# Rebalancing of evacuation and routing work across VectorE, ScalarE and GpSimd, with a reordered schedule around early expert fetches and the kernel tail

A Trainium2 kernel in Tile, reviewed for correctness before it was run.

## The reference

~~~python
import numpy as np
import jax
import jax.numpy as jnp
def _softmax(x, axis=-1):
    return jax.nn.softmax(x, axis=axis)
def _gelu(x):
    return jax.nn.gelu(x, approximate=True)
def _silu(x):
    return jax.nn.silu(x)
def _sigmoid(x):
    return jax.nn.sigmoid(x)
def _layernorm(x, axis=-1, eps=1e-05):
    m = jnp.mean(x, axis=axis, keepdims=True)
    v = jnp.var(x, axis=axis, keepdims=True)
    return (x - m) / jnp.sqrt(v + eps)
def _scatter_add(tgt, idx, src, axis=0):
    return tgt.at[idx].add(src)
def _segment_sum(src, seg, n):
    return jax.ops.segment_sum(src, seg, n)
kernel_name = 'mk_flamingo_gated_d1_seqx_r4_1268f4'
def setup_inputs(seed: int=0):
    np.random.seed(seed)
    _w = jnp.asarray
    def _rec_inputs():
        import jax
        import jax.numpy as jnp
        _rk = jax.random.key(seed)
        x = 0.002226 + 0.9996 * jax.random.normal(jax.random.fold_in(_rk, 1), (32, 112, 256), jnp.float32)
        _lenS = 112 - jax.random.randint(jax.random.fold_in(_rk, 7), (32,), 0, max(1, 112 // 4) + 1, jnp.int32)
        _lenS2 = 375 - jax.random.randint(jax.random.fold_in(_rk, 8), (32,), 0, max(1, 375 // 4) + 1, jnp.int32)
        _ctx_1024P = jax.random.normal(jax.random.fold_in(_rk, 11), (32, 16, 256), jnp.float32)
        _ctx_1024c = jax.random.dirichlet(jax.random.fold_in(_rk, 511), 0.3 * jnp.ones((16,), jnp.float32), (32, 375))
        _ctx_1024t = jnp.einsum('bsk,bkd->bsd', _ctx_1024c, _ctx_1024P)
        _ctx_1024t = _ctx_1024t * jax.lax.rsqrt(jnp.mean(jnp.square(_ctx_1024t)) + 1e-12) * 0.953939
        ctx_1024 = -0.000125008 + 0.999885 * (_ctx_1024t + 0.3 * jax.random.normal(jax.random.fold_in(_rk, 611), (32, 375, 256), jnp.float32))
        _g = jax.random.normal(jax.random.fold_in(_rk, 9001), (2, 1), jnp.float32)
        _g = jnp.sign(_g) * jnp.maximum(jnp.abs(_g), 1.0) + (_g == 0) * 1.0
        g_xattn = _g[0]
        g_ffn = _g[1]
        return (x, ctx_1024, g_xattn, g_ffn)
    x, ctx_1024, g_xattn, g_ffn = _rec_inputs()
    def _L0_xattn_setup():
        import jax, jax.numpy as jnp
        import numpy as np
        EPS = 1e-05
        def layer_norm(x, g, b):
            mu = jnp.mean(x, axis=-1, keepdims=True)
            var = jnp.var(x, axis=-1, keepdims=True)
            return (x - mu) * jax.lax.rsqrt(var + EPS) * g + b
        key = jax.random.key(seed)
        ks = jax.random.split(key, 8)
        dim, heads, dim_head = (256, 16, 64)
        inner = heads * dim_head
        b, n, m = (8, 1024, 64)
        s = dim ** (-0.5)
        return {'x': jax.random.normal(ks[0], (b, n, dim), jnp.float32), 'latents': jax.random.normal(ks[1], (b, m, dim), jnp.float32), 'ln_m_g': jnp.ones((dim,), jnp.float32), 'ln_m_b': jnp.zeros((dim,), jnp.float32), 'ln_l_g': jnp.ones((dim,), jnp.float32), 'ln_l_b': jnp.zeros((dim,), jnp.float32), 'Wq': jax.random.normal(ks[2], (dim, inner), jnp.float32) * s, 'Wkv': jax.random.normal(ks[3], (dim, 2 * inner), jnp.float32) * s, 'Wout': jax.random.normal(ks[4], (inner, dim), jnp.float32) * s}
    _L0_xattn_all = _L0_xattn_setup()
    _L0_xattn_in = {k: v for k, v in _L0_xattn_all.items() if k in ('ln_m_g', 'ln_m_b', 'ln_l_g', 'ln_l_b', 'Wq', 'Wkv', 'Wout')}
    del _L0_xattn_all
    def _L0_ffn_setup():
        import jax, jax.numpy as jnp
        import numpy as np
        TOP_K = 2
        key = jax.random.key(seed)
        ks = jax.random.split(key, 6)
        B, S, D, F, E = (2, 512, 256, 1024, 8)
        sd = 1.0 / np.sqrt(D)
        sf = 1.0 / np.sqrt(F)
        return {'x': jax.random.normal(ks[0], (B, S, D), jnp.float32), 'gate_w': jax.random.normal(ks[1], (D, E), jnp.float32) * sd, 'w1': jax.random.normal(ks[2], (E, D, F), jnp.float32) * sd, 'b1': jax.random.normal(ks[3], (E, F), jnp.float32) * 0.01, 'w2': jax.random.normal(ks[4], (E, F, D), jnp.float32) * sf, 'b2': jax.random.normal(ks[5], (E, D), jnp.float32) * 0.01}
    _L0_ffn_all = _L0_ffn_setup()
    _L0_ffn_in = {k: v for k, v in _L0_ffn_all.items() if k in ('gate_w', 'w1', 'b1', 'w2', 'b2')}
    del _L0_ffn_all
    return {'x': x, 'ctx_1024': ctx_1024, 'g_xattn': g_xattn, 'g_ffn': g_ffn, 'L0_xattn_ln_m_g': _L0_xattn_in['ln_m_g'], 'L0_xattn_ln_m_b': _L0_xattn_in['ln_m_b'], 'L0_xattn_ln_l_g': _L0_xattn_in['ln_l_g'], 'L0_xattn_ln_l_b': _L0_xattn_in['ln_l_b'], 'L0_xattn_Wq': _L0_xattn_in['Wq'], 'L0_xattn_Wkv': _L0_xattn_in['Wkv'], 'L0_xattn_Wout': _L0_xattn_in['Wout'], 'L0_ffn_gate_w': _L0_ffn_in['gate_w'], 'L0_ffn_w1': _L0_ffn_in['w1'], 'L0_ffn_b1': _L0_ffn_in['b1'], 'L0_ffn_w2': _L0_ffn_in['w2'], 'L0_ffn_b2': _L0_ffn_in['b2']}
def reference(x, ctx_1024, g_xattn, g_ffn, L0_xattn_ln_m_g, L0_xattn_ln_m_b, L0_xattn_ln_l_g, L0_xattn_ln_l_b, L0_xattn_Wq, L0_xattn_Wkv, L0_xattn_Wout, L0_ffn_gate_w, L0_ffn_w1, L0_ffn_b1, L0_ffn_w2, L0_ffn_b2):
    import jax
    import jax.numpy as jnp
    def _L0_xattn_ref(x, latents, ln_m_g, ln_m_b, ln_l_g, ln_l_b, Wq, Wkv, Wout):
        import jax, jax.numpy as jnp
        import numpy as np
        EPS = 1e-05
        def layer_norm(x, g, b):
            mu = jnp.mean(x, axis=-1, keepdims=True)
            var = jnp.var(x, axis=-1, keepdims=True)
            return (x - mu) * jax.lax.rsqrt(var + EPS) * g + b
        heads, dim_head = (16, 64)
        scale = dim_head ** (-0.5)
        x = layer_norm(x, ln_m_g, ln_m_b)
        lat = layer_norm(latents, ln_l_g, ln_l_b)
        b, m, _ = lat.shape
        q = lat @ Wq
        kv_input = jnp.concatenate([x, lat], axis=1)
        kv = kv_input @ Wkv
        k, v = jnp.split(kv, 2, axis=-1)
        def split_heads(t):
            return t.reshape(t.shape[0], t.shape[1], heads, dim_head).transpose(0, 2, 1, 3)
        q, k, v = (split_heads(q), split_heads(k), split_heads(v))
        dots = jnp.einsum('bhid,bhjd->bhij', q, k) * scale
        attn = jax.nn.softmax(dots, axis=-1)
        out = jnp.einsum('bhij,bhjd->bhid', attn, v)
        out = out.transpose(0, 2, 1, 3).reshape(b, m, heads * dim_head)
        return out @ Wout
    def _L0_ffn_ref(x, gate_w, w1, b1, w2, b2):
        import jax, jax.numpy as jnp
        import numpy as np
        TOP_K = 2
        B, S, D = x.shape
        T = B * S
        xf = x.reshape(T, D)
        gate_scores = jax.nn.softmax(xf @ gate_w, axis=-1)
        topk_scores, topk_idx = jax.lax.top_k(gate_scores, TOP_K)
        topk_scores = topk_scores / jnp.sum(topk_scores, axis=-1, keepdims=True)
        h = jax.nn.gelu(jnp.einsum('td,edf->etf', xf, w1) + b1[:, None, :], approximate=False)
        y = jnp.einsum('etf,efd->etd', h, w2) + b2[:, None, :]
        tok = jnp.arange(T)
        y_sel = y[topk_idx.T, tok[None, :]]
        out = jnp.einsum('kt,ktd->td', topk_scores.T, y_sel)
        return out.reshape(B, S, D)
    x = x + jnp.tanh(g_xattn[0]) * _L0_xattn_ref(ctx_1024, _layernorm(x, axis=-1), L0_xattn_ln_m_g, L0_xattn_ln_m_b, L0_xattn_ln_l_g, L0_xattn_ln_l_b, L0_xattn_Wq, L0_xattn_Wkv, L0_xattn_Wout)
    x = x + jnp.tanh(g_ffn[0]) * _L0_ffn_ref(_layernorm(x, axis=-1), L0_ffn_gate_w, L0_ffn_w1, L0_ffn_b1, L0_ffn_w2, L0_ffn_b2)
    return x
_drawn_inputs = setup_inputs
def setup_inputs(seed=0):
    import zlib
    import numpy as np
    out = dict(_drawn_inputs(seed))
    spreads = {'L0_xattn_ln_m_g': (1.0, 0.2),
     'L0_xattn_ln_m_b': (0.0, 0.1),
     'L0_xattn_ln_l_g': (1.0, 0.2),
     'L0_xattn_ln_l_b': (0.0, 0.1)}
    factors = {'L0_ffn_b1': 8.0, 'L0_ffn_b2': 8.0}
    for name, (base, spread) in spreads.items():
        noise = np.random.default_rng([zlib.crc32(name.encode()), seed]).standard_normal(out[name].shape)
        drawn = base * np.exp(spread * noise) if base else spread * noise
        out[name] = jnp.asarray(drawn.astype(out[name].dtype))
    for name, factor in factors.items():
        out[name] = (out[name] * factor).astype(out[name].dtype)
    return out
~~~

## The kernel before

This version passed the check below.

Parts that the change does not touch are left out, as marked.

~~~python
from contextlib import ExitStack
import concourse.bass as bass
import concourse.tile as tile
from concourse import mybir
from concourse.masks import make_identity
from concourse._compat import with_exitstack
F32 = mybir.dt.float32
I32 = mybir.dt.int32
AF = mybir.ActivationFunctionType
ALU = mybir.AluOpType
AX = mybir.AxisListType
ET = mybir.EngineType
PSUM = bass.MemoryType.PSUM
EPS = 1e-5
HEADS = 16
DH = 64
BIG = 3.0e38
@with_exitstack
def kernel_body(
    ctx: ExitStack,
    tc: tile.TileContext,
    x: bass.AP,
# ... lines 23 to 38 left out
):
    nc = tc.nc
    P = 128
    B, S, D = x.shape
    SC = lat_ctx.shape[1]
    INNER = wq.shape[1]
    E, _, FF = w1.shape
    KD = D // P
    NF = FF // P
    NP = HEADS // 2
    CC = 3
    CP = SC // CC
    NK = SC + S
    T = B * S
    CAP = T
    PADS = E * CAP
    NSLOT = 2 * T // P + E - 1
    NE = 6
    NB = 3
    SURE = NSLOT - 3
    AHEAD = 4
    C = D + 4
    TS = T // P
    SB = P // 16
# ... lines 63 to 67 left out
    NCK = 4
    KC = (NK + NCK - 1) // NCK
    NKP = NCK * KC
# ... lines 71 to 73 left out
    NG = NP // 2
    outf = out.rearrange("b s d -> (b s) d")
    xf = x.rearrange("b s d -> (b s) d")
    const = ctx.enter_context(tc.tile_pool(name="const", bufs=1))
    dram = ctx.enter_context(tc.tile_pool(name="dram", bufs=1, space=bass.MemoryType.DRAM))
    xg = dram.tile([E * CAP + P, C], F32, name="xg")
    b1d = dram.tile([E, P, NF], F32, name="b1d")
    gwd = dram.tile([E, D], F32, name="gwd")
    ident = const.tile([P, P], F32, name="ident")
    make_identity(nc, ident)
    nhalf = const.tile([P, 4], F32, name="nhalf")
    nc.gpsimd.memset(nhalf, -0.5)
    rank = const.tile([P, E], F32, name="rank")
    for e in range(E):
        nc.gpsimd.memset(rank[:, e : e + 1], float(E - e))
    eoff = const.tile([P, E], F32, name="eoff")
    for e in range(E):
        nc.gpsimd.memset(eoff[:, e : e + 1], float(e * CAP))
    ones = const.tile([P, P], F32, name="ones")
    nc.gpsimd.memset(ones, 1.0)
    before = const.tile([P, P], F32, name="before")
# ... lines 95 to 104 left out
    tok = const.tile([P, TS], I32, name="tok")
    nc.gpsimd.iota(tok, pattern=[[P, TS]], base=0, channel_multiplier=1)
    pad = const.tile([P, C], F32, name="pad")
# ... lines 108 to 111 left out
    tokf = const.tile([P, 2], F32, name="tokf")
    nc.vector.tensor_copy(tokf, tok[:, :2])
    row = const.tile([P, 1], F32, name="row")
# ... lines 115 to 117 left out
    sums = {
        tag: [const.tile([P, E + 4], F32, name=f"sums{tag}_{n}") for n in range(4)] for tag in "ab"
# ... lines 120 to 123 left out
    lg = const.tile([P, TS, E], F32, name="lg")
    macc = const.tile([P, E], F32, name="macc")
    nc.gpsimd.memset(macc, 0.0)
    tg = const.tile([P, 3], F32, name="tg")
    gw_sb = const.tile([P, E, D], F32, name="gw_sb")
    lnT = const.tile([P, 4 * KD], F32, name="lnT")
    b1T = const.tile([P, E * NF], F32, name="b1T")
# ... lines 131 to 134 left out
    if True:
        at = ctx
        mp = at.enter_context(tc.tile_pool(name="map", bufs=1))
        wp = at.enter_context(tc.tile_pool(name="wattn", bufs=1))
        small = at.enter_context(tc.tile_pool(name="small", bufs=3))
        proj = at.enter_context(tc.tile_pool(name="proj", bufs=2))
        rows = at.enter_context(tc.tile_pool(name="rows", bufs=2))
        rt = at.enter_context(tc.tile_pool(name="rt", bufs=2))
        soft = at.enter_context(tc.tile_pool(name="soft", bufs=2))
        ps_m = at.enter_context(tc.tile_pool(name="ps_m", bufs=4, space=PSUM))
        ps_s = at.enter_context(tc.tile_pool(name="ps_s", bufs=2, space=PSUM))
        ends, soon = ExitStack(), ExitStack()
        kvp = ends.enter_context(tc.tile_pool(name="kvp", bufs=2))
        qk = ends.enter_context(tc.tile_pool(name="qk", bufs=2))
        wkvp = ends.enter_context(tc.tile_pool(name="wkvp", bufs=1))
        io = soon.enter_context(tc.tile_pool(name="io", bufs=3, side="right"))
        wqp = soon.enter_context(tc.tile_pool(name="wqp", bufs=1, side="right"))
        lnrows = wqp.tile([4 * KD, P], F32, name="lnrows")
        b1rows = wqp.tile([E * NF, P], F32, name="b1rows")
        slot = wqp.tile([P, P], F32, name="slot")
# ... lines 155 to 161 left out
        wq_sb = wqp.tile([P, KD, INNER], F32, name="wq_sb")
        half = INNER // 2
        w11, w12, w22, s1, s2, s3, s4 = (
            wkvp.tile([P, 2, half], F32, name=f"wkv_{n}")
            for n in ("11", "12", "22", "s1", "s2", "s3", "s4")
        )
        wo_sb = wp.tile([P, NP, D], F32, name="wo_sb")
# ... lines 169 to 173 left out
        def load(b):
            xin[b] = io.tile([S, 1, D], F32, tag="xin", name=f"xin_{b}", bufs=4)
            nc.sync.dma_start(xin[b][:, 0, :], x[b])
            cin[b] = io.tile([CP, CC, D], F32, tag="cin", name=f"cin_{b}")
            rows = lat_ctx[b].rearrange("(p c) d -> p c d", c=CC)
            for lo, hi in ((0, S), (S, CP)):
                nc.sync.dma_start(cin[b][lo:hi], rows[lo:hi])
        def stat(st, mv, c, src):
            nc.vector.bn_stats(st[:, c, :], src)
            nc.vector.bn_aggr(mv[:, c, :], st[:, c, :])
        def ln_parts(b):
            st = small.tile([CP, CC + 1, 6], F32, tag="stc", name=f"stc_{b}")
            mv = small.tile([CP, CC + 1, 2], F32, tag="mvc", name=f"mvc_{b}")
            rs = small.tile([CP, CC + 1], F32, tag="rsc", name=f"rsc_{b}")
# ... lines 188 to 190 left out
            def roots():
                gp = nc.gpsimd
                ve = small.tile([CP, CC + 1], F32, tag="vec", name=f"vec_{b}")
# ... lines 194 to 198 left out
                if b > 1:
                    shift[b] = small.tile([CP, CC + 1], F32, tag="sh", name=f"sh_{b}")
                    for r, c in ((slice(CP), slice(CC)), (slice(S), slice(CC, CC + 1))):
                        gp.tensor_scalar(ve[r, c], mv[r, c, 0], -1.0, None, ALU.mult)
                        gp.tensor_tensor(shift[b][r, c], ve[r, c], rs[r, c], ALU.mult)
            def apply(dst, src, rows, c, r):
                if b > 1:
                    nc.scalar.activation(
# ... lines 207 to 216 left out
            def latents_apply():
                lat[b] = io.tile([S, 1, D], F32, tag="lat", name=f"lat_{b}", bufs=2)
# ... lines 219 to 224 left out
        def turn(b, k, eng=None):
            if b % 2 == 0 and k == 0:
                kvT[b // 2] = kvp.tile([P, KD, 2, NKP], F32, tag="kvT", name=f"kvT_{b}")
                nc.gpsimd.memset(kvT[b // 2][:, :, :, NK:], 0.0)
            ps = ps_m.tile([P, 512], F32, tag="m", name=f"ps_turn_{b}_{k}")
# ... lines 230 to 244 left out
        def q_unit(g, i):
            qT[g, i] = qk.tile([P, 2, S], F32, tag="qT", name=f"qT_{g}_{i}", bufs=6)
            ps = ps_m.tile([P, 2, S], F32, tag="m", name=f"ps_q_{g}_{i}")
# ... lines 248 to 262 left out
        def input_sums(g):
            (a0, b0), (a1, b1) = ([kvT[g][:, k, u, :] for u in range(2)] for k in range(KD))
            tT[g] = kvp.tile([P, 4, NKP], F32, tag="tT", name=f"tT_{g}")
# ... lines 266 to 270 left out
        def k_plain(b, i):
            ps = ps_m.tile([P, 512], F32, tag="m", name=f"ps_k_{b}_{i}")
# ... lines 273 to 281 left out
            kT[b, i] = qk.tile([P, NK], F32, tag="kT", name=f"kT_{b}_{i}", bufs=6)
            nc.scalar.copy(kT[b, i], ps[:, :NK])
        def seven(kv, j):
# ... lines 285 to 289 left out
            def new(at, n):
                if kv == 0:
                    if n is None:
                        v[at] = qk.tile([P, NK], F32, tag="tmpk", name=f"tmpk_{j}", bufs=1)
                    else:
                        v[at] = kT[n] = qk.tile(
                            [P, NK], F32, tag="kT", name=f"kT_{n[0]}_{n[1]}", bufs=6
                        )
                elif n is None:
                    v[at] = qk.tile([KC, NCK, P], F32, tag="tmpv", name=f"tmpv_{j}", bufs=1)
                else:
                    v[at] = vv[j][:, :, n[0] - a, n[1] // NG, :]
            def product(n, w, x):
                if kv == 0:
                    ps = ps_m.tile([P, 512], F32, tag="m", name=f"ps_k_{j}_{n}")[:, :NK]
                    nc.tensor.matmul(
                        ps, lhsT=w[:, 0, i * P : (i + 1) * P], rhs=x[:, :NK], start=True, stop=True
                    )
                else:
                    ps = ps_m.tile([KC, NCK, P], F32, tag="m", name=f"ps_v_{j}_{n}")
                    for c in range(NCK):
                        nc.tensor.matmul(
                            ps[:, c, :],
                            lhsT=x[:, c * KC : (c + 1) * KC],
                            rhs=w[:, 1, i * P : (i + 1) * P],
                            start=True,
                            stop=True,
                        )
                return ps
            def add(o, l, r):
                nc.gpsimd.tensor_tensor(v[o], v[l], v[r], ALU.add)
            def p1():
                if kv == 1:
                    vv[j] = proj.tile([KC, NCK, 2, 2, P], F32, tag="vv", name=f"vv_{j}")
                new("11", (a, i))
                nc.scalar.copy(v["11"], product(1, w11, a0))
            def p6():
                new("t", None)
                nc.scalar.copy(v["t"], product(6, s2, t2))
                add("t", "11", "t")
            def p7():
                new("21", (a, i + NG))
                nc.scalar.copy(v["21"], product(7, s3, t3))
                add("21", "t", "21")
            def p5():
                new("22", (b, i + NG))
                nc.scalar.copy(v["22"], product(5, s1, t1))
                new("12", (b, i))
                add("12", "t", "22")
                add("22", "21", "22")
            def last(at, n, w, x):
                nc.vector.tensor_tensor(v[at], product(n, w, x), v[at], ALU.add)
            return (
                [p1, p6, p7, p5],
                [
# ... lines 345 to 348 left out
            )
        pss, nmx, ex, sm, exT = {}, {}, {}, {}, {}
        exs = [[const.tile([S, 2, NKP], F32, name=f"ex_{n}_{p}") for p in range(2)] for n in range(2)]
        for n in range(2):
            for p in range(2):
                nc.gpsimd.memset(exs[n][p][:, :, NK:], 0.0)
        def heads_of(n):
            g, m = divmod(n, 2 * NG)
            return 2 * g + m % 2, (m // 2, m // 2 + NG)
        def scores(n):
            b, pairs = heads_of(n)
            for i in pairs:
                ps = ps_s.tile([S, 2, 512], F32, tag="s", name=f"ps_s_{b}_{i}")
# ... lines 362 to 371 left out
            for i in pairs:
                nmx[b, i] = soft.tile([S, 2], F32, tag="nmx", name=f"nmx_{b}_{i}", bufs=4)
# ... lines 374 to 376 left out
        def exps(n, p):
# ... lines 378 to 380 left out
            sm[b, i] = soft.tile([S, 2], F32, tag="sm", name=f"sm_{b}_{i}", bufs=4)
# ... lines 382 to 390 left out
        def norm(n, p):
            b, i = heads_of(n)[0], heads_of(n)[1][p]
            rc = soft.tile([S, 2], F32, tag="rc", name=f"rc_{b}_{i}", bufs=4)
# ... lines 394 to 396 left out
        def turn_attn(n, h):
            b, i, j = heads_of(n)[0], heads_of(n)[1][h // 2], h % 2
            ps = ps_m.tile([KC, NCK, S], F32, tag="m", name=f"ps_t_{b}_{i}_{j}")
            for c in range(NCK):
                nc.tensor.transpose(
                    ps[:, c, :], ex[b, i][:, j, c * KC : (c + 1) * KC], ident[:S, :S]
                )
            exT[b, i, j] = soft.tile([KC, NCK, S], F32, tag="exT", name=f"exT_{b}_{i}_{j}", bufs=9)
            nc.vector.tensor_copy(exT[b, i, j], ps)
        def attend(j):
            g, i = divmod(j, NG)
            ps = ps_m.tile([P, 2, 2 * S], F32, tag="m", name=f"ps_o_{j}")
            for r in range(2):
                for x in range(2):
                    for c, (_, m) in enumerate(keys):
                        for y in range(2):
                            nc.tensor.matmul(
                                ps[y * DH : (y + 1) * DH, r, x * S : (x + 1) * S],
                                lhsT=vv[j][:m, c, x, r, y * DH : (y + 1) * DH],
                                rhs=exT[2 * g + x, i + r * NG, y][:m, c, :],
                                start=(c == 0),
                                stop=(c == NCK - 1),
                            )
            t, end = 2 * g * S, 2 * (g + 1) * S
            while t < end:
                slab, at = divmod(t, P)
                n = min(P - at, end - t)
                if slab not in outT:
                    outT[slab] = soft.tile([P, NP, P], F32, tag="outT", name=f"outT_{slab}", bufs=3)
                o = t - 2 * g * S
                nc.scalar.copy(outT[slab][:, i::NG, at : at + n], ps[:, :, o : o + n])
                t += n
        xr, sel, topv = {}, {}, {}
        ps_p, rsx, mvx, x1 = {}, {}, {}, {}
        def load_slab(i):
            x1[i] = rows.tile([P, D], F32, tag="x1", name=f"x1_{i}")
            nc.sync.dma_start(x1[i], xf[i * P : (i + 1) * P, :])
        def project(i):
            g, j = group[i]
            if j == 0:
                xr[g] = rows.tile([P, groups[g], 2, C], F32, tag="xr", name=f"xr_{g}")
                nc.gpsimd.memset(xr[g][:, :, :, D + 2 :], 0.0)
            ps_p[i] = ps_m.tile([P, D], F32, tag="m", name=f"ps_p_{i}")
# ... lines 440 to 448 left out
        def residual(i):
# ... lines 450 to 453 left out
            st = small.tile([P, 1, 6], F32, tag="stx", name=f"stx_{i}")
            mvx[i] = small.tile([P, 1, 2], F32, tag="mvx", name=f"mvx_{i}")
            stat(st, mvx[i], 0, x1[i])
            def root():
                ve = small.tile([P, 1], F32, tag="vex", name=f"vex_{i}")
                nc.gpsimd.tensor_scalar(ve, mvx[i][:, 0, 1:2], EPS, None, ALU.add)
                rsx[i] = small.tile([P, 1], F32, tag="rsx", name=f"rsx_{i}")
                nc.gpsimd.tensor_tensor(rsx[i], ve, nhalf[:, :1], ALU.pow)
            soon_.append(root)
        def normed(i):
            g, j = group[i]
            nc.vector.tensor_scalar(
                xr[g][:, j, 0, :D], x1[i], mvx[i][:, 0, 0:1], rsx[i], ALU.subtract, ALU.mult
            )
            soon_.append(lambda: nc.gpsimd.tensor_copy(xr[g][:, j, 1, :D], xr[g][:, j, 0, :D]))
        def logits_of(i, lo, hi):
            g, j = group[i]
            for e in range(lo, hi):
                junk = rt.tile([P, D], F32, tag="junk", name=f"junk_{i}_{e}", bufs=1)
                nc.vector.tensor_tensor_reduce(
                    junk,
                    xr[g][:, j, 0, :D],
                    gw_sb[:, e, :],
                    1.0,
                    0.0,
                    ALU.mult,
                    ALU.add,
                    lg[:, i, e : e + 1],
                )
        def over_e(v):
            return v.unsqueeze(2).to_broadcast([P, v.shape[1], E])
        def over_b(v, n):
            return v.unsqueeze(1).to_broadcast([P, n, E])
        def first_largest(src, n, g, found):
            mx = rt.tile([P, src.shape[1]], F32, tag=f"mx{n}", name=f"mx{n}_{g}")
            at = rt.tile([P, src.shape[1], E], F32, tag=f"sel{n}", name=f"sel{n}_{g}")
            top = rt.tile([P, src.shape[1]], F32, tag=f"top{n}", name=f"top{n}_{g}")
            found[f"m{n}"], found[f"s{n}"] = mx, at
            def largest():
                nc.vector.tensor_reduce(mx, src, AX.X, ALU.max)
                nc.vector.tensor_tensor(at, src, over_e(mx), ALU.is_equal)
            def where_first():
                nc.vector.tensor_tensor(at, at, over_b(rank, src.shape[1]), ALU.mult)
                nc.vector.tensor_reduce(top, at, AX.X, ALU.max)
            def first():
                nc.vector.tensor_tensor(at, at, over_e(top), ALU.is_equal)
            return [largest, where_first, first]
        def route_parts(g):
            RG, b0 = groups[g], begin[g]
            logits = lg[:, b0 : b0 + RG, :]
            v = {}
            def new(tag, shape, dtype=F32):
                v[tag] = rt.tile(shape, dtype, tag=tag, name=f"{tag}_{g}")
                return v[tag]
            choice = first_largest(logits, 1, g, v)
            new("rest", [P, RG, E])
            choice += first_largest(v["rest"], 2, g, v)
            first, second = choice[2], choice[5]
            def rest():
                first()
                nc.vector.scalar_tensor_tensor(
                    v["rest"], v["s1"], -BIG, logits, ALU.mult, ALU.add
                )
            def apart():
                second()
                th = new("th", [P, RG])
                nc.vector.tensor_tensor(th, v["m1"], v["m2"], ALU.subtract)
            choice[2], choice[5] = rest, apart
            def both():
                nc.scalar.activation(v["th"], v["th"], AF.Tanh, scale=0.5)
                nc.vector.tensor_tensor(new("both", [P, RG, E]), v["s1"], v["s2"], ALU.add)
                nc.vector.tensor_copy(new("had", [P, RG, E])[:, 0, :], macc)
            def counts():
                both, had = v["both"], v["had"]
                for j in range(1, RG):
                    nc.vector.tensor_tensor(
                        had[:, j, :], had[:, j - 1, :], both[:, j - 1, :], ALU.add
                    )
                nc.vector.tensor_tensor(macc, had[:, RG - 1, :], both[:, RG - 1, :], ALU.add)
            def places():
                ps = ps_m.tile([P, RG, E], F32, tag="m", name=f"ps_pos_{g}")
                v["ps"] = ps
                nc.tensor.matmul(
                    ps, lhsT=before, rhs=v["both"], start=True, stop=False
                )
                nc.tensor.matmul(ps, lhsT=ones, rhs=v["had"], start=False, stop=True)
            def gates():
                place = new("place", [P, RG, E])
                nc.vector.tensor_tensor(place, v["ps"], over_b(eoff, RG), ALU.add)
                if g == 0:
                    strangers()
                half = new("half", [P, RG])
                nc.vector.tensor_scalar(half, v["th"], tg[:, 2:3], None, ALU.mult)
                nc.vector.tensor_scalar(xr[g][:, :, 0, D], half, tg[:, 2:3], None, ALU.add)
                nc.vector.tensor_scalar(
                    xr[g][:, :, 1, D], half, -1.0, tg[:, 2:3], ALU.mult, ALU.add
                )
                for k in range(2):
                    soon_.append(
                        lambda k=k: nc.gpsimd.tensor_copy(
                            xr[g][:, :, k, D + 1].bitcast(I32), tok[:, b0 : b0 + RG]
                        )
                    )
            def slots_of():
                place = v["place"]
                slot = new("slot", [P, 2, RG])
                for k, s in enumerate((v["s1"], v["s2"])):
                    nc.vector.tensor_tensor(s, s, place, ALU.mult)
                    nc.vector.tensor_reduce(slot[:, k, :], s, AX.X, ALU.add)
                sloti = new("sloti", [P, 2, RG], I32)
                nc.vector.tensor_copy(sloti, slot)
                for j in range(RG):
                    for k in range(2):
                        outgoing.append(
                            lambda j=j, k=k: nc.gpsimd.indirect_dma_start(
                                out=xg[:, :],
                                out_offset=bass.IndirectOffsetOnAxis(
                                    ap=sloti[:, k, j : j + 1], axis=0
                                ),
                                in_=xr[g][:, j, k, :],
                                in_offset=None,
                            )
                        )
            def strangers():
                far = new("far", [P, 2, E])
                nc.vector.tensor_tensor(
                    far, tokf.unsqueeze(2).to_broadcast([P, 2, E]), v["ps"][:, :2, :], ALU.subtract
                )
                nc.vector.scalar_tensor_tensor(
                    far, v["both"][:, :2, :], float(T), far, ALU.mult, ALU.add
                )
            def stranger_hits(j, e):
                v["hit"] = rt.tile([P, 2, P], F32, tag="hit", name=f"hit_{j}_{e}", bufs=1)
                nc.vector.tensor_tensor(
                    v["hit"],
                    slot.unsqueeze(1).to_broadcast([P, 2, P]),
                    v["far"][:, j, e : e + 2].unsqueeze(2).to_broadcast([P, 2, P]),
                    ALU.is_equal,
                )
            def stranger_ids(j, e):
                if j == 0 and e == 0:
                    new("one", [P, E])
                ps = ps_m.tile([P, 2], F32, tag="m", name=f"ps_ids_{j}_{e}")
                for n in range(2):
                    nc.tensor.matmul(
                        ps[:, n : n + 1],
                        lhsT=v["hit"][:, n, :],
                        rhs=tokf[:, j : j + 1],
                        start=True,
                        stop=True,
                    )
                at = v["one"][:, e : e + 2]
                if j == 0:
                    nc.vector.tensor_copy(at, ps)
                else:
                    nc.vector.tensor_tensor(at, ps, at, ALU.add)
            def strangers_out():
                idi = new("idi", [P, E], I32)
                nc.vector.tensor_copy(idi, v["one"])
                nc.sync.dma_start(
                    xg[:PADS, D + 1 : D + 2].rearrange("(e p) o -> p e o", p=CAP)[:P].bitcast(I32),
                    idi.unsqueeze(2),
                )
            parts = choice + [both, counts, places, gates, slots_of]
            return parts, (stranger_hits, stranger_ids, strangers_out)
        def counted():
            ps = ps_m.tile([P, E], F32, tag="m", name=f"ps_count_{nc.next_id()}")
            nc.tensor.matmul(ps, lhsT=ones, rhs=macc, start=True, stop=True)
            return ps
        def whole_blocks(tag, rows_, less, up):
            whole = mp.tile([P, E], I32, name=f"whole{tag}")
            if less is None:
                nc.vector.tensor_scalar(whole, rows_, up, None, ALU.add)
            else:
                nc.vector.scalar_tensor_tensor(whole, rows_, up, less, ALU.add, ALU.subtract)
            nc.vector.tensor_single_scalar(whole, whole, -P, op=ALU.bitwise_and)
            size = sums[tag][0]
            nc.vector.tensor_copy(size[:, 4:], whole)
            for n in range(3):
                src, dst = sums[tag][n : n + 2]
                nc.vector.tensor_tensor(
                    dst[:, 4:], src[:, 4:], src[:, 4 - (1 << n) : E + 4 - (1 << n)], ALU.add
                )
            return size[:, 4:], sums[tag][3][:, 3:]
        def located(tag, first, start, last):
            begun = mp.tile([P, E], F32, name=f"begun{tag}")
            where = mp.tile([P, 4], F32, name=f"where{tag}")
            one = mp.tile([P, 1], F32, name=f"one{tag}")
            nc.vector.tensor_scalar(begun, first[:, :E], row, None, ALU.is_le)
            nc.vector.tensor_reduce(where[:, 0:1], begun, AX.X, ALU.add)
            nc.vector.tensor_tensor(
                begun[:, : E - 1], begun[:, : E - 1], begun[:, 1:], ALU.subtract
            )
            step = mp.tile([P, E], F32, name=f"step{tag}")
# ... lines 648 to 666 left out
            wherei = mp.tile([P, 4], I32, name=f"wherei{tag}")
# ... lines 668 to 670 left out
        def locate_early():
            full, first = whole_blocks("a", found.pop("ps"), None, 0.0)
            taken = mp.tile([P, E], F32, name="taken")
# ... lines 674 to 679 left out
            found["start"] = mp.tile([P, E], F32, name="start")
# ... lines 681 to 684 left out
            last = found["last"] = mp.tile([P, 1], F32, name="last")
            begun = mp.tile([P, E], F32, name="begunl")
# ... lines 687 to 697 left out
        def weight_buffers(pool, n):
            weights_of.append(
                (
                    pool.tile([P, KD, FF], F32, name=f"w1_{n}"),
                    pool.tile([P, NF], F32, name=f"b1_{n}"),
                    pool.tile([P, NF, D], F32, name=f"w2_{n}"),
                    pool.tile([P, D], F32, name=f"b2_{n}"),
# ... lines 705 to 716 left out
        def fetch_rows(t):
            r = number(t, 1, PADS)
            i, new = (t - NE) % (AHEAD + 1 + NE), AHEAD + 1
            if t < NE or i >= new:
                xs[t] = found["early"].tile([P, C], F32, tag="xs", name=f"xs_{t}", bufs=NE)
            else:
                xs[t] = found["rows"].tile([P, C], F32, tag="xs", name=f"xs_{t}", bufs=new)
            nc.sync.dma_start(xs[t], xg[bass.ds(r, P), :])
        def fetch_weights(t):
            e = number(t, 0, E - 1)
            new = {"cond": number(t, 2, 1)} if t >= NB else {}
# ... lines 728 to 735 left out
        def turn_rows(t, copy=None):
            ps = ps_m.tile([P, KD, P], F32, tag="m", name=f"ps_x_{t}")
            for k in range(KD):
                nc.tensor.transpose(ps[:, k, :], xs[t][:, k * P : (k + 1) * P], ident)
            xsT[t] = found["tiles" if t > 0 else "early"].tile(
# ... lines 741 to 743 left out
        def hidden(t, lo=0, hi=NF):
            w1t, b1t, _, _ = weights_of[t % NB]
            if lo == 0:
                hid[t] = found["tiles"].tile([P, NF, P], F32, tag="h", name=f"h_{t}")
            for f in range(lo, hi):
                ps = ps_m.tile([P, P], F32, tag="m", name=f"ps_h_{t}_{f}")
# ... lines 750 to 758 left out
        def second(t):
            w2t = weights_of[t % NB][2]
            psy[t] = ps_s.tile([P, D], F32, tag="s", name=f"ps_y_{t}")
# ... lines 762 to 769 left out
        def biased(t):
            ys[t] = found["tiles"].tile([P, D], F32, tag="y", name=f"y_{t}")
# ... lines 772 to 786 left out
        def others(ends):
            ends.close()
            more = ctx.enter_context(tc.tile_pool(name="wexp2", bufs=1))
            found["rows"] = ctx.enter_context(tc.tile_pool(name="rows2", bufs=1))
            found["tiles"] = ctx.enter_context(tc.tile_pool(name="tiles", bufs=2))
# ... lines 792 to 800 left out
        for n, v in enumerate((ln_m_g, ln_m_b, ln_l_g, ln_l_b)):
            nc.scalar.dma_start(
                lnrows[n * KD : (n + 1) * KD, :], v.rearrange("(k p) -> k p", p=P)
            )
        def key_value_weights(eng, kv, lo, hi):
            for w, k, h in ((w11, 0, 0), (s3, 0, 1), (w12, 1, 0), (w22, 1, 1)):
                c = kv * INNER + h * half
                eng.dma_start(w[:, kv, lo:hi], wkv[k * P : (k + 1) * P, c + lo : c + hi])
        def query_weights(eng, lo, hi):
            for h in range(2):
                c = slice(h * half + lo, h * half + hi)
# ... lines 812 to 829 left out
        (f0, t0), (f1, t1), (ln_now, then[2]) = (ln_parts(b) for b in range(3))
        def do(parts):
            for part in parts:
                part()
        def now():
            while soon_:
                soon_.pop(0)()
        def idle(w):
            ps = ps_m.tile([P, 4, P], F32, tag="m", name=f"ps_idle_{w}")
# ... lines 839 to 842 left out
        ps = ps_m.tile([P, 4 * KD], F32, tag="m", name="ps_ln")
# ... lines 844 to 879 left out
        def b1_turned():
            ps = ps_m.tile([P, E * NF], F32, tag="m", name="ps_b1")
# ... lines 882 to 886 left out
        LAST = B * NG
# ... lines 888 to 890 left out
        for n in range(LAST):
# ... lines 892 to 929 left out
            if nb < B:
# ... lines 931 to 937 left out
                if m == 4:
                    for h, part in enumerate(input_sums(g + 1)):
                        dve[h].append(part)
                if m in (6, 7) and nb + 2 < B or n == 1:
                    u = m - 4 if m > 1 else 1
                    ln_now, then[nb + u] = ln_parts(nb + u)
                    for h in range(4):
                        dve[h].append(ln_now[h])
            if n == 1:
                nc.scalar.activation(tg[:, :2], tg[:, :2], AF.Tanh)
                nc.scalar.mul(tg[:, 2:3], tg[:, 1:2], 0.5)
            if n == 3:
                dve[2].append(b1_turned)
            for u in range(2):
                i = ended(2 * g - 2 + u) if g > 0 else None
                if m == 6 + u and ended(2 * g + u) is not None:
                    load_slab(ended(2 * g + u))
                if i is None:
                    continue
                if m == 0:
                    pe[2 + 2 * u].append(lambda i=i: project(i))
                if m == u:
                    dve[3 - 3 * u].append(lambda i=i: residual(i))
                if m == 2 + 2 * u:
                    dve[0].append(lambda i=i: normed(i))
                    for h in range(1, 4):
                        dve[h].append(lambda h=h, i=i: logits_of(i, 2 * h - 2, 2 * h))
                if m == 3 + 2 * u:
                    dve[0].append(lambda i=i: logits_of(i, 6, 8))
                    if group[i][1] == groups[group[i][0]] - 1:
                        r, (hits, ids, ids_out) = route_parts(group[i][0])
                        extra = [[], []] + [[part] for part in r[:10]]
                        if group[i][0] == 0:
                            at = [(j, e) for j in range(2) for e in range(0, E, 2)]
                            for k in range(len(at) + 1):
                                extra.append([lambda p=p: ids(*p) for p in at[k - 1 : k] if k > 0])
                                extra[-1] += [lambda p=p: hits(*p) for p in at[k : k + 1]]
                            extra.append([ids_out])
                        extra.append(r[10:])
            if n == LAST - 8:
                pe[0].append(lambda: found.update(ps=counted()))
                early = locate_early()
                dve[1].append(lambda: next(early))
            if n == LAST - 7:
                for h in range(3):
                    dve[h].append(lambda: next(early))
            if n == LAST - 6:
                soon.close()
                weight_buffers(ctx.enter_context(tc.tile_pool(name="wexp", bufs=1, side="right")), 0)
                found["early"] = ctx.enter_context(tc.tile_pool(name="early", bufs=1, side="right"))
                for t in range(NE):
                    fetch_rows(t)
                fetch_weights(0)
            if n == LAST - 3:
                pe[4].append(lambda: turn_rows(0))
            if n == LAST - 2:
                pe[0] += [lambda: others(ends), lambda: hidden(0, 0, 1)]
                pe[1] += [lambda: hidden(0, 1, 3)]
                pe[2] += [lambda: hidden(0, 3, 5)]
                pe[3].append(lambda: hidden(0, 5, 7))
                pe[4] += [lambda: hidden(0, 7, 8), lambda: turn_rows(1, nc.scalar.copy)]
            if n == LAST - 1:
                for h in range(4):
                    pe[h].append(lambda h=h: hidden(1, 2 * h, 2 * h + 2))
                pe[4].append(lambda: turn_rows(2, nc.scalar.copy))
            if n > 0 and n % 2 == 0:
                attend(n // 2 - 1)
            more = n + 1 < LAST
            if more:
                scores(n + 1)
                exps(n + 1, 0)
            for h in range(5):
                for unit in slots[h] + pe[h]:
                    unit()
                if h == 4:
                    break
                turn_attn(n, h)
                then_ = soon_[:]
                del soon_[:]
                do(then_)
                for part in dve[h]:
                    part()
                if outgoing:
                    outgoing.pop(0)()
                if extra:
                    do(extra.pop(0))
                if more and h == 0:
                    exps(n + 1, 1)
                if more and h in (1, 3):
                    norm(n + 1, h // 2)
        i, g = TS - 2, len(groups) - 1
        while extra:
            do(extra.pop(0))
        now()
        do(outgoing)
        del outgoing[:]
        attend(LAST // 2 - 1)
        hidden(2, 0, 2)
        for u in range(2):
            project(i + u)
        residual(i)
        now()
        second(0)
        residual(i + 1)
        now()
        normed(i)
        now()
        logits_of(i, 0, 4)
        hidden(2, 2, 8)
        normed(i + 1)
        now()
        logits_of(i, 4, E)
        biased(0)
        fetch_weights(3)
        logits_of(i + 1, 0, E)
        turn_rows(3, nc.scalar.copy)
        r, _ = route_parts(g)
        do(r[:7])
        second(1)
        fetch_weights(4)
        r[7]()
        second(2)
        fetch_weights(5)
        r[8]()
        found["ps"] = counted()
        r[9]()
        now()
        r[10]()
        do(outgoing)
        locate_late()
        combine(0)
        combine(1)
        for t in range(NE, NE + AHEAD):
            fetch_rows(t)
        hidden(3)
        turn_rows(4)
        combine(2)
        def run(begin, end, follow):
            for t in range(begin, end):
                hidden(t)
                if t + 1 < end:
                    turn_rows(t + 1)
                if t > begin or follow:
                    second(t - 1)
                    combine(t - 1)
                if NE <= t < end - AHEAD:
                    fetch_rows(t + AHEAD)
                if follow and t + 2 < end:
                    fetch_weights(t + 2)
            second(end - 1)
            combine(end - 1)
        run(4, SURE, True)
        order.close()
        more = number(SURE, 3, 1, (ET.SP, ET.PE, ET.DVE, ET.Activation, ET.Pool))
        with tc.If(more):
            for t in range(SURE, NSLOT):
                fetch_rows(t)
# ... lines 1095 to 1097 left out
_INS = [
# ... lines 1099 to 1103 left out
_OUTS = [((32, 112, 256), "float32")]
def kernel(**inputs):
# ... lines 1106 to 1112 left out
    for name in _INS:
        a = _np.ascontiguousarray(inputs[name])
        arrays[f"in_{name}_dram"] = a
        args.append(nc.dram_tensor(f"in_{name}_dram", a.shape, _mybir.dt.from_np(a.dtype), kind="ExternalInput").ap())
    for i, (shape, dtype) in enumerate(_OUTS):
        dt = _mybir.dt.from_np(_np.dtype(dtype))
        args.append(nc.dram_tensor(f"out_{i}_dram", shape, dt, kind="ExternalOutput").ap())
# ... lines 1120 to 1125 left out
~~~

## The change

The change fuses the PSUM evacuation of products 6 and 7 of the seven-product projection with the additions that follow, and sends one of every four attention transposes through ScalarE. Most small routing operations move from VectorE to GpSimd, and routing is cut into thirteen shorter stages that alternate between the engines, while the last group stays on VectorE. Softmax normalisation is issued earlier in each step and the early row fetches one step later. In the tail, the bias of blocks 1 and 2 is added before their weight buffers are refilled.

~~~diff
--- before.py
+++ after.py
@@ -324,14 +324,12 @@
                 new("11", (a, i))
                 nc.scalar.copy(v["11"], product(1, w11, a0))
             def p6():
                 new("t", None)
-                nc.scalar.copy(v["t"], product(6, s2, t2))
-                add("t", "11", "t")
+                nc.vector.tensor_tensor(v["t"], product(6, s2, t2), v["11"], ALU.add)
             def p7():
                 new("21", (a, i + NG))
-                nc.scalar.copy(v["21"], product(7, s3, t3))
-                add("21", "t", "21")
+                nc.vector.tensor_tensor(v["21"], product(7, s3, t3), v["t"], ALU.add)
             def p5():
                 new("22", (b, i + NG))
                 nc.scalar.copy(v["22"], product(5, s1, t1))
                 new("12", (b, i))
@@ -401,9 +399,9 @@
                 nc.tensor.transpose(
                     ps[:, c, :], ex[b, i][:, j, c * KC : (c + 1) * KC], ident[:S, :S]
                 )
             exT[b, i, j] = soft.tile([KC, NCK, S], F32, tag="exT", name=f"exT_{b}_{i}_{j}", bufs=9)
-            nc.vector.tensor_copy(exT[b, i, j], ps)
+            (nc.scalar.copy if h == 2 else nc.vector.tensor_copy)(exT[b, i, j], ps)
         def attend(j):
             g, i = divmod(j, NG)
             ps = ps_m.tile([P, 2, 2 * S], F32, tag="m", name=f"ps_o_{j}")
             for r in range(2):
@@ -483,83 +481,64 @@
         def over_e(v):
             return v.unsqueeze(2).to_broadcast([P, v.shape[1], E])
         def over_b(v, n):
             return v.unsqueeze(1).to_broadcast([P, n, E])
-        def first_largest(src, n, g, found):
-            mx = rt.tile([P, src.shape[1]], F32, tag=f"mx{n}", name=f"mx{n}_{g}")
-            at = rt.tile([P, src.shape[1], E], F32, tag=f"sel{n}", name=f"sel{n}_{g}")
-            top = rt.tile([P, src.shape[1]], F32, tag=f"top{n}", name=f"top{n}_{g}")
-            found[f"m{n}"], found[f"s{n}"] = mx, at
-            def largest():
-                nc.vector.tensor_reduce(mx, src, AX.X, ALU.max)
-                nc.vector.tensor_tensor(at, src, over_e(mx), ALU.is_equal)
-            def where_first():
-                nc.vector.tensor_tensor(at, at, over_b(rank, src.shape[1]), ALU.mult)
-                nc.vector.tensor_reduce(top, at, AX.X, ALU.max)
-            def first():
-                nc.vector.tensor_tensor(at, at, over_e(top), ALU.is_equal)
-            return [largest, where_first, first]
-        def route_parts(g):
+        def route_parts(g, eng):
             RG, b0 = groups[g], begin[g]
             logits = lg[:, b0 : b0 + RG, :]
             v = {}
             def new(tag, shape, dtype=F32):
                 v[tag] = rt.tile(shape, dtype, tag=tag, name=f"{tag}_{g}")
                 return v[tag]
-            choice = first_largest(logits, 1, g, v)
-            new("rest", [P, RG, E])
-            choice += first_largest(v["rest"], 2, g, v)
-            first, second = choice[2], choice[5]
+            def largest(n, src):
+                nc.vector.tensor_reduce(new(f"m{n}", [P, RG]), src, AX.X, ALU.max)
+            def equal(n, src):
+                at = new(f"s{n}", [P, RG, E])
+                nc.vector.tensor_tensor(at, src, over_e(v[f"m{n}"]), ALU.is_equal)
+                eng.tensor_tensor(at, at, over_b(rank, RG), ALU.mult)
+            def first(n):
+                nc.vector.tensor_reduce(new(f"top{n}", [P, RG]), v[f"s{n}"], AX.X, ALU.max)
             def rest():
-                first()
-                nc.vector.scalar_tensor_tensor(
-                    v["rest"], v["s1"], -BIG, logits, ALU.mult, ALU.add
-                )
+                nc.vector.tensor_tensor(v["s1"], v["s1"], over_e(v["top1"]), ALU.is_equal)
+                eng.tensor_scalar(new("rest", [P, RG, E]), v["s1"], -BIG, None, ALU.mult)
+                eng.tensor_tensor(v["rest"], v["rest"], logits, ALU.add)
             def apart():
-                second()
-                th = new("th", [P, RG])
-                nc.vector.tensor_tensor(th, v["m1"], v["m2"], ALU.subtract)
-            choice[2], choice[5] = rest, apart
-            def both():
+                nc.vector.tensor_tensor(v["s2"], v["s2"], over_e(v["top2"]), ALU.is_equal)
+                eng.tensor_tensor(new("th", [P, RG]), v["m1"], v["m2"], ALU.subtract)
+                eng.tensor_tensor(new("both", [P, RG, E]), v["s1"], v["s2"], ALU.add)
+            def counts():
+                both, had = v["both"], new("had", [P, RG, E])
+                eng.tensor_copy(had[:, 0, :], macc)
+                for j in range(1, RG):
+                    eng.tensor_tensor(had[:, j, :], had[:, j - 1, :], both[:, j - 1, :], ALU.add)
+                eng.tensor_tensor(macc, had[:, RG - 1, :], both[:, RG - 1, :], ALU.add)
+            def places():
                 nc.scalar.activation(v["th"], v["th"], AF.Tanh, scale=0.5)
-                nc.vector.tensor_tensor(new("both", [P, RG, E]), v["s1"], v["s2"], ALU.add)
-                nc.vector.tensor_copy(new("had", [P, RG, E])[:, 0, :], macc)
-            def counts():
-                both, had = v["both"], v["had"]
-                for j in range(1, RG):
-                    nc.vector.tensor_tensor(
-                        had[:, j, :], had[:, j - 1, :], both[:, j - 1, :], ALU.add
-                    )
-                nc.vector.tensor_tensor(macc, had[:, RG - 1, :], both[:, RG - 1, :], ALU.add)
-            def places():
                 ps = ps_m.tile([P, RG, E], F32, tag="m", name=f"ps_pos_{g}")
                 v["ps"] = ps
-                nc.tensor.matmul(
-                    ps, lhsT=before, rhs=v["both"], start=True, stop=False
-                )
+                nc.tensor.matmul(ps, lhsT=before, rhs=v["both"], start=True, stop=False)
                 nc.tensor.matmul(ps, lhsT=ones, rhs=v["had"], start=False, stop=True)
             def gates():
                 place = new("place", [P, RG, E])
                 nc.vector.tensor_tensor(place, v["ps"], over_b(eoff, RG), ALU.add)
                 if g == 0:
                     strangers()
                 half = new("half", [P, RG])
-                nc.vector.tensor_scalar(half, v["th"], tg[:, 2:3], None, ALU.mult)
-                nc.vector.tensor_scalar(xr[g][:, :, 0, D], half, tg[:, 2:3], None, ALU.add)
-                nc.vector.tensor_scalar(
+                eng.tensor_scalar(half, v["th"], tg[:, 2:3], None, ALU.mult)
+                eng.tensor_scalar(xr[g][:, :, 0, D], half, tg[:, 2:3], None, ALU.add)
+                eng.tensor_scalar(
                     xr[g][:, :, 1, D], half, -1.0, tg[:, 2:3], ALU.mult, ALU.add
                 )
                 for k in range(2):
-                    soon_.append(
-                        lambda k=k: nc.gpsimd.tensor_copy(
-                            xr[g][:, :, k, D + 1].bitcast(I32), tok[:, b0 : b0 + RG]
-                        )
+                    nc.gpsimd.tensor_copy(
+                        xr[g][:, :, k, D + 1].bitcast(I32), tok[:, b0 : b0 + RG]
                     )
             def slots_of():
-                place = v["place"]
+                for s in (v["s1"], v["s2"]):
+                    eng.tensor_tensor(s, s, v["place"], ALU.mult)
+            def out_to():
                 slot = new("slot", [P, 2, RG])
                 for k, s in enumerate((v["s1"], v["s2"])):
-                    nc.vector.tensor_tensor(s, s, place, ALU.mult)
                     nc.vector.tensor_reduce(slot[:, k, :], s, AX.X, ALU.add)
                 sloti = new("sloti", [P, 2, RG], I32)
                 nc.vector.tensor_copy(sloti, slot)
                 for j in range(RG):
@@ -613,9 +592,23 @@
                 nc.sync.dma_start(
                     xg[:PADS, D + 1 : D + 2].rearrange("(e p) o -> p e o", p=CAP)[:P].bitcast(I32),
                     idi.unsqueeze(2),
                 )
-            parts = choice + [both, counts, places, gates, slots_of]
+            parts = [
+                lambda: largest(1, logits),
+                lambda: equal(1, logits),
+                lambda: first(1),
+                rest,
+                lambda: largest(2, v["rest"]),
+                lambda: equal(2, v["rest"]),
+                lambda: first(2),
+                apart,
+                counts,
+                places,
+                gates,
+                slots_of,
+                out_to,
+            ]
             return parts, (stranger_hits, stranger_ids, strangers_out)
         def counted():
             ps = ps_m.tile([P, E], F32, tag="m", name=f"ps_count_{nc.next_id()}")
             nc.tensor.matmul(ps, lhsT=ones, rhs=macc, start=True, stop=True)
@@ -964,17 +957,17 @@
                         dve[h].append(lambda h=h, i=i: logits_of(i, 2 * h - 2, 2 * h))
                 if m == 3 + 2 * u:
                     dve[0].append(lambda i=i: logits_of(i, 6, 8))
                     if group[i][1] == groups[group[i][0]] - 1:
-                        r, (hits, ids, ids_out) = route_parts(group[i][0])
-                        extra = [[], []] + [[part] for part in r[:10]]
+                        r, (hits, ids, ids_out) = route_parts(group[i][0], nc.gpsimd)
+                        extra = [[part] for part in r[:11]]
                         if group[i][0] == 0:
                             at = [(j, e) for j in range(2) for e in range(0, E, 2)]
                             for k in range(len(at) + 1):
                                 extra.append([lambda p=p: ids(*p) for p in at[k - 1 : k] if k > 0])
                                 extra[-1] += [lambda p=p: hits(*p) for p in at[k : k + 1]]
                             extra.append([ids_out])
-                        extra.append(r[10:])
+                        extra += [[part] for part in r[11:]]
             if n == LAST - 8:
                 pe[0].append(lambda: found.update(ps=counted()))
                 early = locate_early()
                 dve[1].append(lambda: next(early))
@@ -984,16 +977,17 @@
             if n == LAST - 6:
                 soon.close()
                 weight_buffers(ctx.enter_context(tc.tile_pool(name="wexp", bufs=1, side="right")), 0)
                 found["early"] = ctx.enter_context(tc.tile_pool(name="early", bufs=1, side="right"))
+                fetch_weights(0)
+            if n == LAST - 5:
                 for t in range(NE):
                     fetch_rows(t)
-                fetch_weights(0)
             if n == LAST - 3:
                 pe[4].append(lambda: turn_rows(0))
             if n == LAST - 2:
-                pe[0] += [lambda: others(ends), lambda: hidden(0, 0, 1)]
-                pe[1] += [lambda: hidden(0, 1, 3)]
+                pe[0].append(lambda: others(ends))
+                pe[1] += [lambda: hidden(0, 0, 3)]
                 pe[2] += [lambda: hidden(0, 3, 5)]
                 pe[3].append(lambda: hidden(0, 5, 7))
                 pe[4] += [lambda: hidden(0, 7, 8), lambda: turn_rows(1, nc.scalar.copy)]
             if n == LAST - 1:
@@ -1011,8 +1005,10 @@
                     unit()
                 if h == 4:
                     break
                 turn_attn(n, h)
+                if more and h in (1, 3):
+                    norm(n + 1, h // 2)
                 then_ = soon_[:]
                 del soon_[:]
                 do(then_)
                 for part in dve[h]:
@@ -1022,10 +1018,8 @@
                 if extra:
                     do(extra.pop(0))
                 if more and h == 0:
                     exps(n + 1, 1)
-                if more and h in (1, 3):
-                    norm(n + 1, h // 2)
         i, g = TS - 2, len(groups) - 1
         while extra:
             do(extra.pop(0))
         now()
@@ -1050,20 +1044,20 @@
         biased(0)
         fetch_weights(3)
         logits_of(i + 1, 0, E)
         turn_rows(3, nc.scalar.copy)
-        r, _ = route_parts(g)
-        do(r[:7])
+        r, _ = route_parts(g, nc.vector)
+        do(r[:8])
         second(1)
+        biased(1)
         fetch_weights(4)
-        r[7]()
+        r[8]()
         second(2)
+        biased(2)
         fetch_weights(5)
-        r[8]()
+        r[9]()
         found["ps"] = counted()
-        r[9]()
-        now()
-        r[10]()
+        do(r[10:])
         do(outgoing)
         locate_late()
         combine(0)
         combine(1)
~~~

## The check

The check is the build for the chip, then a run in the instruction-level simulator with its race detector on. The run must end, and the outputs must be finite and agree with the reference within bounds. The ways it can end:

A. it passes
B. a data race: two accesses to the same memory (SBUF, PSUM or DRAM) that nothing orders, a PSUM bank conflict among them
C. a semaphore race: a wait that different increments can meet, or an increment or clear that is not ordered with a wait and can change what the wait sees
D. deadlock or hang: instructions wait on each other for ever, whether the build finds the cycle, the simulator stops, or the run times out
E. NaN or inf turns up in an output or on the way
F. wrong values: finite, but they differ from the reference by more than the check allows
G. a read of memory that was never written or still holds another tile's data, or an access out of bounds
H. the build refuses the kernel: no space, an operand or instruction that the hardware rules do not allow, or a check of the builder such as low-precision accumulation
I. the chip stops the program with an error

## The review, before the run

**Fused evacuations.** `nc.vector.tensor_tensor(v["t"], product(6, s2, t2), v["11"], ALU.add)` has one PSUM input and one SBUF input. The Trainium skill's PSUM page allows a VectorE instruction at most one PSUM tensor, so this is legal. Shapes agree: `[P, NK]` for keys and `[KC, NCK, P]` for values. `v["11"]` is written in `p1`, before its use. `tmpk` and `tmpv` have one slot each, and the last reader, `add("12", "t", "22")`, precedes the next `p6`. The arithmetic is unchanged.

**exT on ScalarE for h == 2.** The tile, shape and nine slots are unchanged. Safe.

**Routing on GpSimd.** The PSUM reads in `place`, `strangers` and `stranger_ids` all stay on `nc.vector`. `rest` computes `-BIG*s1` and then adds the logits. It stays finite and equals the old fused form. `th`, `both`, `had` and `macc` are each written before they are read in code order. The lambdas read `v["rest"]` only when they run.

**Stage counts.** There are 13 parts: `r[:11]` ends with `gates`, and `r[11:]` is `slots_of` and `out_to`. The old list used 2 + 10 + 1 = 13 pops, and the new one uses 11 + 2 = 13. Group 0 uses 23 in both. `extra` is therefore overwritten no sooner than before. The first part now pops at h = 0, but `dve[0]` has already run `logits_of(i, 6, 8)`. Safe.

**norm, fetches and hidden.** `norm(n+1, 0)` at h = 1 and `norm(n+1, 1)` at h = 3 still follow their `exps`. `fetch_rows` at `LAST - 5` is later than before, so more scatters precede it. `hidden(0, 0, 3)` follows `others(ends)`, which opens the `tiles` pool. Safe.

**Tail bias, the least trusted place.** The `tiles` pool has `bufs=2`, and `ys[t] = found["tiles"].tile([P, D], F32, tag="y", ...)` gives no larger number. Before the change, `biased(0)` took slot 0. By the code order, `biased(1)` first ran around `combine(1)`, and `biased(2)` around `combine(2)`, after `combine(0)` had freed a slot. Now `biased(0)`, `biased(1)` and `biased(2)` all come before `combine(0)`. That makes three live `y` tiles for two slots.

`y_2` must wait for the last reader of `y_0`, in `combine(0)`. Between them stand `r[9]`, `counted()`, `do(r[10:])`, `do(outgoing)` and `locate_late()`. With the last group on `nc.vector`, `gates`, `slots_of` and `out_to` are VectorE work behind `biased(2)`.

If each engine keeps code order, the cycle closes:
- `biased(2)` waits for `combine(0)`.
- `combine(0)` is queued after the outgoing scatters on GpSimd.
- The scatters need `sloti` from `out_to`.
- `out_to` stands behind `biased(2)` on VectorE.

If blocked work may be overtaken, no data dependency runs from `biased(2)` to `combine(0)`, and the kernel builds. The old tail already had a third `hid` tile: `hidden(2, 0, 2)` precedes `second(0)`. But there the blocked writer does not share a queue with the PE work that frees the slot, so that case survives ordered queues and settles nothing.

The stack `order`, closed just before `tc.If(more)`, together with the `soon_` deferrals and the hand-placed stages, suggests that engine order is pinned here. Its definition is not shown.

**Other tail checks.** `biased(1)` frees a `ps_s` slot earlier. Putting `biased` before `fetch_weights(4)` and `fetch_weights(5)` also protects the b2 buffers. `combine` must skip a bias already applied. It evidently does so for block 0, and for 1 and 2 this is assumed.

**Remaining doubts.** GpSimd `tensor_scalar` with an immediate and a `[P, 1]` scalar together is new here, with a small chance of refusal.

Chances: A 37%, B 3%, C 1%, D 46%, E 1%, F 6%, G 2%, H 3%, I 1%.

Forecast: D

## The result

The version deadlocked.

~~~text
DeadlockException: Deadlock detected!
Tile y_2_18119 (needed by I-18120, InstTensorTensor from kernel.py::765) is waiting for a slot of tag 'y' of pool 'tiles' (bufs=2); all of that tag's slots are held by y_0_18029, y_1_18094.
If the tiles on a line above must be live at the same time, raise bufs= for their tag or give some of them another tag.
  line 1114, in kernel: with _tile.TileContext(nc) as tc:
~~~

## The repair

A later version passed the same check. Against the failing version:

~~~diff
--- before.py
+++ after.py
@@ -755,19 +755,19 @@
             for f in range(NF):
                 nc.tensor.matmul(
                     psy[t],
                     lhsT=hid[t][:, f, :],
                     rhs=w2t[:, f, :],
                     start=(f == 0),
                     stop=(f == NF - 1),
                 )
         def biased(t):
-            ys[t] = found["tiles"].tile([P, D], F32, tag="y", name=f"y_{t}")
+            ys[t] = found["tiles"].tile([P, D], F32, tag="y", name=f"y_{t}", bufs=3)
             nc.vector.tensor_tensor(ys[t], psy.pop(t), weights_of[t % NB][3], ALU.add)
         def combine(t):
             if t not in ys:
                 biased(t)
             y = ys.pop(t)
             nc.vector.tensor_scalar(y, y, xs[t][:, D : D + 1], None, ALU.mult)
             nc.gpsimd.indirect_dma_start(
                 out=outf,
                 out_offset=bass.IndirectOffsetOnAxis(
~~~

## Why

The fault is the two calls added to the tail, `biased(1)` after `second(1)` and `biased(2)` after `second(2)`, with only two slots behind them. `ys[t] = found["tiles"].tile([P, D], F32, tag="y", name=f"y_{t}")` gives no `bufs`, and the pool was opened with `bufs=2`.

The tail, in code order:
1. `biased(0)` writes `y_0` and takes the first slot.
2. `biased(1)` writes `y_1` and takes the second.
3. `biased(2)` needs a slot for `y_2`. This is the waiter.
4. `r[9]()`, `counted()`, `do(r[10:])`, `do(outgoing)` and `locate_late()` follow.
5. `combine(0)` and `combine(1)` come next. They hold the last uses of `y_0` and `y_1`: the `nc.vector.tensor_scalar(y, y, ...)` and presumably the indirect DMA that follows it, whose source the hunk cuts off. These are the holders' releases.

The waiter therefore stands before both releases, with three live tiles against two slots. The write in `biased` and the multiply in `combine` are both VectorE instructions. If VectorE keeps code order, the multiply on `y_0` cannot run until the write of `y_2` has run, and that write cannot run until `y_0` is released. The tool names this point: `y_2` waits, `y_0` and `y_1` hold. Counting on from the repair's hunk header, line 765 is the `nc.vector.tensor_tensor` in `biased`.

The version before called `biased` directly in the tail only for block 0. `combine` calls `biased(t)` only `if t not in ys`, so `y_1` was first written in `combine(1)` and `y_2` in `combine(2)`, after `combine(0)` in code. Two slots were enough.

The repair is a single line, `bufs=3` on the `y` tile. `y_2` then has its own slot. The next tile is `y_3`, first written through `combine(3)` in `run(4, SURE, True)`. There `combine(0)` already precedes it in code, so its wait points backwards. From there each shown trip writes one `y` tile and combines it at once. This cures the cause: the three tiles really are live together. The cost is one more slot of 256 × 4 = 1024 bytes per partition.

Nothing else differs, and that version passed the whole check. The fused evacuations, the ScalarE copy of `exT`, the routing on GpSimd, the new stage list and the moved fetches are therefore not faults under this check.

Moving `biased(2)` after `combine(0)` should also remove the cycle, but it would put it after `fetch_weights(5)`, which by the rotation `t % NB` should refill the same weight set (5 % 3 = 2). The version before had that order too and passed; the body of `fetch_weights` is mostly left out, but it shows a `cond` for `t >= NB`. The move was not run.

The evidence does not settle what kept `combine(0)` from being taken ahead of the blocked write. No data dependency from `biased(2)` to `combine(0)` is visible. The stack `order`, closed before the `tc.If`, may pin engine order, but its definition is left out. The longer path through the scatters and `out_to` may also exist; it is not needed for the cycle.

## On a chip

The build stopped, so there is no program to run on a chip. If the same order were issued with hand-placed semaphores and two buffers, VectorE would wait for an increment that depends on an instruction behind it in its own queue and would hang; without that wait, `y_2` would overwrite a `y` tile not yet combined. This rests on the code and on the Trainium skill's PSUM page, which states that the VectorE queue is strictly first in, first out; neither case was run.

## The review in hindsight

The review was right in letter and place. The deciding step was to count live tiles against slots in code order: "That makes three live `y` tiles for two slots", with the release of `y_0` placed in `combine(0)`, behind `biased(2)`.

Its cycle was longer than needed. It went through the GpSimd scatters, `sloti` and `out_to`, while `combine` has a VectorE multiply of its own on `y`, which closes the loop directly if VectorE keeps code order. The body of `combine` is left out of the printed kernel, so this is no fault of the review.

Its doubt, "If blocked work may be overtaken", kept 37% on a pass. The run answers it for this kernel: the release of `y_0` or `y_1` was not taken ahead of the blocked write. Its contrast with the third `hid` tile fits the runs, since that case stands in both the version that passed before and the one that passed after, although the engine that writes `hid` is in left-out lines.

Its small worry about a GpSimd `tensor_scalar` with an immediate and a `[P, 1]` scalar is closed by the repaired version, which keeps that code and passed.

## What to carry to other kernels

When the first write of a tile is moved earlier, list the tiles of that tag in code order and count how many are live together, written but not yet past their last use; if that count exceeds the tag's `bufs`, some write must wait for work that comes later in the code, as the third `hid` tile does here. Check whether the releasing work, or anything it depends on, stands behind the waiting write on the same engine, because then the wait can point at work behind it in the same queue. A `bufs` that suited a write-then-use pattern must be counted again when a tail starts several tiles ahead of their use.
